# A change to a kernel

A Trainium2 kernel in raw Bass. Each change is traced through the code before it is run; then its result is given, and at the end why.

## The inputs

The reference program's inputs, by name, type and shape:

~~~text
x: float32 [8, 256, 256]
ctx_1024: float32 [8, 120, 256]
mask_1x1xSxS2_ik0: int32 [1, 1, 256, 120]
L0_xattn_w_q: float32 [256, 256]
L0_xattn_w_k: float32 [256, 256]
L0_xattn_w_v: float32 [256, 256]
L0_xattn_w_o: float32 [256, 256]
L0_ffn_gate_w: float32 [256, 64]
L0_ffn_shared_gate_w: float32 [256, 1]
L0_ffn_shared_gate_up_w: float32 [256, 1024]
L0_ffn_shared_down_w: float32 [512, 256]
L0_ffn_expert_gate_up_w: float32 [64, 256, 256]
L0_ffn_expert_down_w: float32 [64, 128, 256]
L1_xattn_W_q: float32 [256, 256]
L1_xattn_b_q: float32 [256]
L1_xattn_W_k: float32 [256, 256]
L1_xattn_b_k: float32 [256]
L1_xattn_W_v: float32 [256, 256]
L1_xattn_b_v: float32 [256]
L1_xattn_W_o: float32 [256, 256]
L1_xattn_b_o: float32 [256]
L1_ffn_gate_weight: float32 [32, 256]
L1_ffn_gate_bias: float32 [32]
L1_ffn_w_gate: float32 [32, 256, 128]
L1_ffn_w_up: float32 [32, 256, 128]
L1_ffn_w_down: float32 [32, 128, 256]
L1_ffn_shared_w_gate: float32 [256, 128]
L1_ffn_shared_w_up: float32 [256, 128]
L1_ffn_shared_w_down: float32 [128, 256]
L1_ffn_anchor_w_gate: float32 [16, 256, 64]
L1_ffn_anchor_w_up: float32 [16, 256, 64]
L1_ffn_anchor_w_down: float32 [16, 64, 256]
~~~

## The kernel

This version passes the check below. Parts that the changes do not touch are left out, as marked.

~~~python
import numpy as np
import concourse.bass as bass
from concourse import mybir
from contextlib import ExitStack
F32 = mybir.dt.float32
I32 = mybir.dt.int32
U32 = mybir.dt.uint32
ALU = mybir.AluOpType
ACT = mybir.ActivationFunctionType
AX = mybir.AxisListType
P = 128
D = 256
NT = 16
# ... lines 14 to 16 left out
ROW = 280
E0 = 64
CAP = 128
R1 = 32
NA = 16
E1 = R1 + NA
# ... lines 23 to 26 left out
Q = 4
NEW = 22
EARLY, BESIDE = 1, 3
FRONT, HELD = 4, 18
# ... lines 31 to 34 left out
DUM = R1 * SEG
SEG_A = DUM + 1
DUM_A = SEG_A + NA * SEG
# ... lines 38 to 43 left out
NU = 2 * NT
LEAD = 7
NR = 33856
def constants():
    p = np.arange(P, dtype=np.float32)[:, None]
    j = np.arange(P, dtype=np.float32)[None, :]
    t = np.arange(NT, dtype=np.float32)[None, :, None] * P + p[:, :, None]
    k = np.arange(8, dtype=np.float32)[None, None, :]
    parts = [
# ... lines 53 to 61 left out
        ("nb1", np.broadcast_to(BIG1 - P * (SEG * j + (j >= R1))[:, :E1], (P, E1))),
        ("part", p),
        ("pad", np.full((P, 8), NEG)),
        ("side", np.concatenate([(p // 32 % 2 == i) & (p % 32 // 16 == j) for i in range(2) for j in range(2)], 1)),
        ("pair", np.broadcast_to((j[:, :64] < 16) | (j[:, :64] >= 48), (P, 64))),
    ]
    at, place, cols = 0, {}, []
    for name, a in parts:
        place[name] = (at, a.shape[1])
        at += a.shape[1]
        cols.append(np.asarray(a, np.float32))
    return np.ascontiguousarray(np.concatenate(cols, 1)), place
def tile_order():
    order, anchors = list(range(AHEAD)), list(range(T1, NTL))
    for i in range(AHEAD, T1):
        order.append(i)
        if (i + 1 - AHEAD) % EVERY == 0:
            order.append(anchors.pop(0))
    return order + anchors
ORDER = tile_order()
ROUTED = ORDER.index(T1 - 1) + 1
FIRST_A = ORDER.index(T1)
def beside(i, late):
    i -= late
    m = i + FRONT if i < 0 else FRONT + i // 3
    if (i >= 0 and i % 3) or not 0 <= m < 12 * (BESIDE - EARLY):
        return None, 0
    g, m = EARLY + m // 12, m % 12
    return (("gate", "up")[m % 2], 4 * g + m // 2) if m < 8 else ("down", 4 * g + m - 8)
class Once:
    def __init__(self, engine, sems):
        self.engine, self.sems, self.had = engine, sems, {}
    def wait_ge(self, name, n):
        if n > self.had.get(name, 0):
            self.engine.wait_ge(self.sems[name], n)
            self.had[name] = n
class Chain:
    def __init__(self, sem):
        self.sem, self.n = sem, 0
    def up(self):
        self.n += 1
        return self.sem, 1
WNAMES = ["wq0", "wk0", "wv0", "wo0", "wq1", "wk1", "wv1", "wo1"]
SIGNALS = (
    ["l_c", "l_ct", "l_mask", "l_wr0", "l_s0", "l_small", "out"]
    + [f"l_x{i}" for i in range(4)] + ["l_" + n for n in WNAMES]
# ... lines 108 to 114 stand in the diff
    + ["a_own", "a_kt", "a_ln", "a_ht", "a_q", "a_ex", "a_pt", "a_rc", "a_ln2", "a_h2t", "a_d", "a_sig", "a_ew", "a_sco"]
    + ["a_ss", "a_sl", "a_at", "a_yt"]
    + ["dv", "d_ln", "d_h", "d_v", "d_cap", "d_mx", "d_pt", "d_cx", "d_x", "d_ln2", "d_hr", "d_lg", "d_sn", "d_sel", "d_ps"]
    + ["d_sum", "d_ri", "d_as", "d_add", "d_xt", "d_wc", "d_di", "d_ac", "d_kt", "d_bq", "d_xc", "d_tot", "d_pad", "d_cnt"]
    + ["d_tab", "d_xf", "d_out"]
)
def build(nc, a, out):
    place = constants()[1]
    ncst = sum(n for _, n in place.values())
    buf0 = nc.dram_tensor("buf0", [E0 * P, ROW], F32)
    buf1 = nc.dram_tensor("buf1", [(DUM_A + 1) * P, ROW], F32)
    yb0 = nc.dram_tensor("yb0", [(2048 + P) * Q, D], F32)
    yb1 = nc.dram_tensor("yb1", [2048 * 6, D], F32)
    yba = nc.dram_tensor("yba", [2048, D], F32)
    x_d = a["x"].rearrange("b s d -> (b s) d").rearrange("(n p) d -> p n d", p=P)
    out_d = out.rearrange("b s d -> (b s) d").rearrange("(n p) d -> p n d", p=P)
    with ExitStack() as ctx:
        def sb(name, shape, dt=F32):
            return ctx.enter_context(nc.sbuf_tensor(name, shape, dt))
        PS = ctx.enter_context(nc.psum_tensor("PS", [P, 8, 512], F32))
        C = sb("C", [P, ncst])
        def cst(name):
            o, n = place[name]
            return C[:, o:o + n]
        ident, upper, ones = cst("ident"), cst("upper"), cst("ones")
        X = sb("X", [P, NT, D])
        H2T = sb("H2T", [P, 2, NT * P])
        WS1 = sb("WS1", [P, 768])
        BX = sb("BX", [P, 4, ROW])
        XT = sb("XT", [P, 3, 2, P])
        SL = sb("SL", [P, 2, P])
        AC = sb("AC", [P, 3, P])
        AT = sb("AT", [P, 2, P])
        YT = sb("YT", [P, 3, D])
        DF = sb("DF", [P, 4])
        WC = sb("WC", [P, 8])
        DI = sb("DI", [P, NTL], I32)
        TE = sb("TE", [P, NTL])
        TI = sb("TI", [P, NTL], I32)
        JK = sb("JK", [P, 2, 2, 8])
        SS_ = sb("SS_", [P, 2, 512])
        AS_ = sb("AS_", [P, 4, 512])
        BO = sb("BO", [P, D])
        BQK = sb("BQK", [P, 4])
        GB = sb("GB", [P, R1])
        WR1 = sb("WR1", [P, 2, R1])
        SIG = sb("SIG", [P, NT])
# ... lines 162 to 179 left out
        Z = sb("Z", [P, ROW])
# ... lines 181 to 222 left out
        EQ = reg(12 * R1).rearrange("p (s n) -> p s n", s=2)
# ... lines 224 to 230 left out
        late = past + 768 * (HELD - 13)
# ... lines 232 to 236 left out
        SG0L = R[:, late:late + 2048].rearrange("p (c n) -> p c n", c=2)
        SD0L = R[:, late + 2048:late + 3072].rearrange("p (c n) -> p c n", c=4)
        W1 = R[:, 0:24576].rearrange("p (e n) -> p e n", e=R1)
        WA = R[:, 24576:28672].rearrange("p (l n) -> p l n", l=NA)
        WD = R[:, 28672:32768].rearrange("p (l n) -> p l n", l=NA)
        YF = R[:, 0:NT * 1536].rearrange("p (s n) -> p s n", s=NT)
        YA = R[:, 24576:24576 + NT * D].rearrange("p (s n) -> p s n", s=NT)
# ... lines 244 to 253 left out
        buf1t = buf1.rearrange("(u p) r -> u p r", p=P)
        S = {name: ctx.enter_context(nc.semaphore(name)) for name in SIGNALS}
# ... lines 256 to 277 left out
        def pause(n):
            for _ in range(n):
                yield
        def step(active):
            for g in list(active):
                if next(g, "end") == "end":
                    active.remove(g)
# ... lines 285 to 298 left out
        def waits_x(w, l, n):
            if l == 0:
                w.wait_ge(f"l_x{n // 4}", 16)
            elif n in (0, 2):
# ... lines 303 to 305 left out
        def sweep(l, main, prepare, finish, first, behind):
            active = [first] if first is not None else []
            for u in range(4 - LEAD, NU + 1):
                if (u + LEAD) % 4 == 0 and (u + LEAD) // 4 < NB:
                    active.append(prepare((u + LEAD) // 4))
                for slot in range(6):
                    main(u, slot)
                    if slot == 4 and u % 2 and 0 <= u - 2:
                        active.append(finish((u - 2) // 2, active))
                    elif u == NU and slot == 5:
                        active.append(finish(NT - 1, active))
                    step(active)
                    if u >= NU - 5 and (slot % 2 or u == NU):
                        step(active)
            active.extend(behind)
            while active:
                step(active)
        block = ctx.enter_context(nc.Block())
        @block.tensor
        def _(e):
            w = Once(e, S)
            def attention(l, behind, ready):
# ... lines 328 to 376 left out
                def scores(u):
# ... lines 378 to 381 left out
                    if l == 0:
                        w.wait_ge("d_cap", 2 * u)
                    elif u:
                        w.wait_ge("a_ex", 64 + max(1, 2 * u - 1))
# ... lines 386 to 392 left out
                def turn(u, half):
                    z = u % 3
                    w.wait_ge("a_ex", 64 * l + 2 * u + half + 1)
                    if u:
                        if l == 0:
                            w.wait_ge("a_pt", 2 * (u - 1) + half + 1)
                        elif half == 0:
# ... lines 400 to 405 left out
                def values(u):
# ... lines 407 to 427 left out
                    x.then_inc(S["s_o"], 1)
                def finish(n, active):
                    s, k = n % 4, n % 2
                    yield from pause(3)
                    pairs = [(CXT[:, k, c, :], wo[:, c, :]) for c in range(2)]
                    w.wait_ge("d_cx", 16 * l + n + 1)
                    w.wait_ge(f"l_{WNAMES[4 * l + 3]}", 16)
                    if l:
                        w.wait_ge("l_small", 128)
                        w.wait_ge("p_set", 4)
                        pairs.append((ones, BO[:, :]))
                    mm(e, bank("wo", n, sem="d_x", n=16 * l + n + 1), pairs).then_inc(S["s_wo"], 1)
                    yield from pause(11)
                    w.wait_ge("d_hr", 16 * l + n + 1)
                    tr2(e, bank("h2t", n, sem="a_h2t", n=16 * l + n + 1), HR[:, n % 6, 0:D]).then_inc(S["s_h2t"], 1)
                    yield from pause(3)
                    w.wait_ge("a_h2t", 16 * l + n + 1)
                    if l == 0:
                        w.wait_ge("l_wr0", 16)
                        m = bank("rt", n, sem="d_lg", n=n + 1)
                        mm(e, m[:, 0:65], [(H2T[:, i, n * P:n * P + P], WR0[:, i, :]) for i in range(2)]).then_inc(S["s_rt"], 1)
                        yield from pause(6)
                    else:
                        w.wait_ge("l_small", 128)
                        m = bank("rt", n, sem="a_sco", n=n + 1)
                        mm(e, m[:, 0:R1], [(H2T[:, i, n * P:n * P + P], WR1[:, i, :]) for i in range(2)]).then_inc(S["s_rt"], 1)
                        yield from pause(14)
                    wd = E1 if l else 64
                    w.wait_ge("d_sel", 16 * l + n + 1)
                    if l:
                        w.wait_ge("d_sum", 17 + n)
                    elif n:
                        w.wait_ge("d_sum", n)
                    else:
                        w.wait_ge("p_set", 1)
                    m = bank("ps", n, sem="d_ps", n=16 * l + n + 1)
                    mm(e, m[:, 0:wd], [(upper, SEL[:, s, 0:wd]), (ones, SUM[:, k, 0:wd])]).then_inc(S["s_ps"], 1)
                    done.add(n)
                    ready.add(n)
                def main(u, slot):
                    v, ahead = u - 1, 0 <= u + 1 < NU
                    if u == NU:
                        if slot == 0:
                            values(u - 2)
                        elif slot == 1:
                            turn(v, 0)
                            turn(v, 1)
                        elif slot == 3:
                            values(v)
                    elif slot == 1 and 0 <= u - 2 < NU:
                        values(u - 2)
                    elif slot == 2 and 0 <= v < NU:
                        turn(v, 0)
                    elif slot == 3:
                        if 0 <= v < NU:
                            turn(v, 1)
                        if ahead and u >= 0:
                            scores(u + 1)
# ... lines 486 to 500 left out
                def tables():
                    while NT - 1 not in done:
# ... lines 503 to 515 left out
                sweep(l, main, prepare, finish, None, behind + ([tables()] if l else []))
            def shared(l, nchunk, gate, up, down, ready, groups):
                k = nchunk * groups[0]
                for g in groups:
                    while NT - 1 not in ready:
# ... lines 521 to 523 left out
                    if l == 0:
                        w.wait_ge("l_s0", 32 if g < EARLY else 64)
                        w.wait_ge("d_cap", 64)
                        w.wait_ge("a_pt", 64)
                    else:
                        w.wait_ge("l_small", 128)
                        w.wait_ge("a_ex", 128)
# ... lines 531 to 553 left out
            def first_chunks():
# ... lines 555 to 557 left out
                w.wait_ge("d_cap", 64)
# ... lines 559 to 630 left out
            for _ in shared(0, 4, lambda c, i: SG0L[:, c, i * P:i * P + P],
# ... lines 632 to 634 left out
            def shared_behind():
                def half(g, weights):
                    w.wait_ge("l_small", 128)
                    w.wait_ge("a_h2t", 16 + 4 * g + 4)
                    w.wait_ge("a_ex", 128)
# ... lines 640 to 683 left out
            for i in range(NTL + 3):
                if i < NTL:
                    regs[i] = e.value_load(TI[0:1, ORDER[i]:ORDER[i] + 1], min_val=0, max_val=(R1 if ORDER[i] < T1 else NA) - 1)
                    turn_rows(E0 + i)
                if 0 <= i - 1 < NTL:
# ... lines 689 to 697 left out
                    for k in range(2):
                        x = e.matmul(PS[:, 2 + j % 2, 0:2 * wd], XT[:, j % 3, k, :],
                                     src[:, bass.ds(regs[j], 1), k * 2 * wd:(k + 1) * 2 * wd].rearrange("p a n -> p (a n)"),
# ... lines 701 to 708 left out
                if 0 <= i - 3 < NTL:
# ... lines 710 to 715 left out
                    left, src = (AT, W1[:, bass.ds(regs[j], 1), 512:768]) if ORDER[j] < T1 else (ATA, WD[:, bass.ds(regs[j], 1), :])
# ... lines 717 to 719 left out
        def _(e):
            w = Once(e, S)
            def clears():
# ... lines 723 to 725 left out
                for r in range(0, 64, 8):
                    e.dma_start(b0f[:, r:r + 8, :], Z[:, :].unsqueeze(1).broadcast_to([P, 8, ROW])).then_inc(S["z_b0"], 16)
                for k in range(17):
                    w.wait_ge("s_s", 2 * k + 2)
                    rs = slice(4 * k, 4 * k + 4)
                    e.dma_start(y0f[:, rs, :], Z[:, 0:D].unsqueeze(1).broadcast_to([P, 4, D])).then_inc(S["z_y0"], 16)
# ... lines 732 to 759 left out
            def e0_load(i):
                s = i % NEW
                if i < NEW:
                    w.wait_ge("s_s", 64)
                    w.wait_ge("s_o", 32)
# ... lines 765 to 773 left out
            def bx0_load(i):
# ... lines 775 to 777 left out
                elif i >= 4:
                    w.wait_ge("s_dn", 4 * EARLY)
                e.dma_start(BXS[i % NBX], buf0[i * P:i * P + P, :]).then_inc(S[f"bx{i % NBX}"], 16)
            for i in range(NT - 6, NT):
                scattered(w, 0, i)
            for i in range(4):
                bx0_load(i)
            w.wait_ge("s_dn", 4 * EARLY)
            for i in range(4, NBX):
                bx0_load(i)
            for i in range(HELD, NEW):
                e0_load(i)
            for i in range(4, 8):
                w_load(i)
            for i in range(E0 + 3):
                if i + NBX < E0:
                    bx0_load(i + NBX)
                if 0 <= i - 3 and i - 3 + NEW < E0:
                    e0_load(i - 3 + NEW)
            def yl_loads():
                all_back(w, E0 - 1)
                for n in range(3):
                    e.dma_start(YL[n % 3], yv0[n * P:n * P + P, :]).then_inc(S[f"yl{n % 3}"], 16)
                for n in range(NT):
                    if n + 3 < NT:
                        waits_x(w, 1, n)
                        e.dma_start(YL[n % 3], yv0[(n + 3) * P:(n + 4) * P, :]).then_inc(S[f"yl{n % 3}"], 16)
                waits_x(w, 1, 0)
                waits_x(w, 1, 2)
                waits_x(w, 1, NT - 1)
                w.wait_ge("s_v", 16)
                w1_load(0)
            yl_loads()
            w.wait_ge("s_s", 128)
            w.wait_ge("s_q", 32)
            w.wait_ge("s_tr", 32)
            w.wait_ge("s_o", 32 + 12)
            for g in range(1, 6):
                w1_load(g)
            w.wait_ge("s_wo", 32)
            w.wait_ge("s_o", 64)
            w.wait_ge("s_t", 128)
            for g in range(6, 8):
                w1_load(g)
            def pad(x):
# ... lines 823 to 829 stand in the diff
                r = e.value_load(TU[0:1, ORDER[i]:ORDER[i] + 1], min_val=0, max_val=DUM_A)
                if i == 0:
                    for n in range(NT - 6, NT):
# ... lines 833 to 847 stand in the diff
                g = E0 + i
                e.dma_start(BXS[g % NBX], buf1t[bass.ds(r, 1), :, :].rearrange("a p r -> (a p) r")).then_inc(
                    S[f"bx{g % NBX}"], 16)
            def yf_load(n):
                if n == 0:
                    w.wait_ge("s_y", E0 + ROUTED)
                    all_back(w, E0 + ROUTED - 1)
                e.dma_start(YF[:, 2 * n:2 * n + 2, :], yv1p[:, 2 * n:2 * n + 2, :]).then_inc(S[f"w1_{n}"], 16)
            for i in range(NBX):
                bx1_load(i)
            for i in range(NTL + 3):
                if i + NBX < NTL:
                    bx1_load(i + NBX)
                if 10 <= i < 42 and i % 4 == 2:
                    pad(R1 + (i - 10) // 4)
                n = i - ROUTED - 3
                if 0 <= n < NB:
                    yf_load(n)
            w.wait_ge("s_y", E0 + NTL)
            all_back(w, E0 + NTL - 1)
            for g in range(4):
                e.dma_start(YA[:, 4 * g:4 * g + 4, :], yva[:, 4 * g:4 * g + 4, :]).then_inc(S[f"ya{g}"], 16)
        @block.gpsimd
        def _(e):
            w = Once(e, S)
            e.memset(Z[:, :], 0.0).then_inc(S["p_z"], 1)
            e.memset(VAR, 0.0).then_inc(S["p_va"], 1)
            e.memset(SUM[:, :, :], 0.0).then_inc(S["p_set"], 1)
# ... lines 876 to 912 stand in the diff
                e.indirect_dma_start(
                    out=yb[:, :], out_offset=bass.IndirectOffsetOnAxis(ap=DI[:, i - E0:i - E0 + 1].bitcast(U32), axis=0),
                    in_=YTS[result(i)[0]], in_offset=None, bounds_check=bound, oob_is_err=False).then_inc(
                        S[f"yt{result(i)[0]}"], 16)
            def add_back(i):
                w.wait_ge("a_yt", i + 1)
                w.wait_ge("d_di", i + 1)
                if i >= Q:
                    slot, n = result(i - Q)
                    w.wait_ge(f"yt{slot}", 16 * n)
                e.indirect_dma_start(
                    out=yb0[:, :], out_offset=bass.IndirectOffsetOnAxis(ap=DI[:, i:i + 1].bitcast(U32), axis=0),
                    in_=YTS0[result(i)[0]], in_offset=None, bounds_check=(2048 + P) * Q - 1,
                    oob_is_err=True, compute_op=ALU.add).then_inc(S[f"yt{result(i)[0]}"], 16)
            w.wait_ge("z_y0", 16 * 17)
            for i in range(E0):
                add_back(i)
            def y_add():
                for n in range(NT):
                    if n not in (0, 2):
                        yl = YL[n % 3]
                        w.wait_ge(f"yl{n % 3}", 16 * (n // 3 + 1))
                        e.tensor_tensor(yl[:, 0:512], yl[:, 0:512], yl[:, 512:1024], ALU.add).then_inc(*py.up())
                        w.wait_ge("p_y", py.n)
                        e.tensor_tensor(yl[:, 0:256], yl[:, 0:256], yl[:, 256:512], ALU.add).then_inc(*py.up())
# ... lines 938 to 953 stand in the diff
        @block.scalar
        def _(e):
            w = Once(e, S)
            own = Chain(S["a_own"])
            e.preload_act_table_set("natural_log_exp_and_others")
            w.wait_ge("p_z", 1)
            for u in (DUM, DUM_A):
                e.dma_start(buf1[u * P:u * P + P, :], Z[:, :]).then_inc(S["z_dum"], 16)
            def attention(l, behind, ready):
                def rstd(s, m, sem):
                    ve, rs = NW[:, s, 0, 0:m], NW[:, s, 1, 0:m]
                    e.activation(ve, ve, ACT.Ln).then_inc(*own.up())
                    w.wait_ge("a_own", own.n)
                    e.activation(rs, ve, ACT.Exp, scale=-0.5).then_inc(S[sem], 1)
                def keys_in(half, odd):
                    w.wait_ge("s_kt", 4 * l + half + 1)
                    src = PS[:, key_bank(l, 0, half), 0:480].rearrange("p (b k) -> p b k", b=4)
                    for side in range(2 * odd, 2 * odd + 2):
                        dst = KALL[:, odd, 0, 4 * half:4 * half + 4, side % 2, :]
                        if l == 0:
                            w.wait_ge("l_c", 16)
                            e.activation(dst, src, ACT.Copy, scale=cst("side")[:, side:side + 1]).then_inc(S["a_kt"], 1)
                        else:
                            w.wait_ge("d_bq", 2)
                            e.activation(dst, src, ACT.Identity, bias=BKM[:, side:side + 1],
                                         scale=cst("side")[:, side:side + 1]).then_inc(S["a_kt"], 1)
                def spread(b):
                    w.wait_ge("d_ln", 8 * l + b + 1)
                    rstd(b % 2, 2, "a_ln")
                def rows_in(b, i):
                    w.wait_ge("s_tr", 16 * l + 2 * b + i + 1)
                    if b > 1:
                        w.wait_ge("s_q", 16 * l + 2 * b - 2)
                    e.copy(HT[:, b % 2, :, i * P:i * P + P], two(misc(l, "ht", 2 * b + i))).then_inc(S["a_ht"], 1)
                def queries_in(b, c):
                    w.wait_ge("s_q", 16 * l + 2 * b + c + 1)
                    if b > 1:
                        w.wait_ge("s_s", 64 * l + 8 * (b - 1))
                    if l == 0:
                        e.activation(QT[:, b % 2, c, :], misc(l, "q", b, c), ACT.Copy, scale=0.25).then_inc(S["a_q"], 1)
                    else:
                        w.wait_ge("d_bq", 2)
# ... lines 996 to 1022 left out
                def exps(u, half):
                    z = u % 3
                    src = SM[:, z, 4 * half:4 * half + 4, :] if l == 0 else ps_scores(l, u, half)
                    w.wait_ge("d_mx", 64 * l + 2 * u + half + 1)
# ... lines 1027 to 1031 left out
                    x.then_inc(S["a_ex"], 1)
                def turned(u, half):
                    r = 2 * (u % 2) + half
                    w.wait_ge("s_t", 64 * l + 2 * u + half + 1)
                    if u > 1:
                        w.wait_ge("s_o", 32 * l + u - 1)
                    e.copy(PT[0:SK, r, :, :], PS[0:SK, 3 + half, :].rearrange("p (h t) -> p h t", h=4)).then_inc(S["a_pt"], 1)
                def rest(n):
                    s = n % 2
                    w.wait_ge("s_o", 32 * l + 2 * n + 2)
# ... lines 1042 to 1046 left out
                def finish(n, active):
                    s, hr = n % 4, HR[:, n % 6, :]
                    yield from pause(9)
                    w.wait_ge("d_ln2", 16 * l + n + 1)
                    rstd(2 + n % 2, 1, "a_ln2")
                    yield from pause(7)
                    w.wait_ge("s_h2t", 16 * l + n + 1)
                    if l:
                        w.wait_ge("s_gu", 16)
                    e.copy(H2T[:, :, n * P:n * P + P], two(misc(l, "h2t", n))).then_inc(S["a_h2t"], 1)
                    yield
                    scattered(w, l, n - 6)
                    e.copy(hr[:, 264:272], cst("d1" if l else "d0")[:, 8 * n:8 * n + 8]).then_inc(S["a_d"], 1)
                    if l == 0:
                        yield from pause(4)
                        w.wait_ge("d_lg", n + 1)
                        e.activation(SIG[:, n:n + 1], SIG[:, n:n + 1], ACT.Exp, scale=-1.0).then_inc(S["a_sig"], 1)
                        yield from pause(2)
                        w.wait_ge("d_sn", n + 1)
                        e.activation(EW8[:, s, :], M8[:, s, :], ACT.Exp, bias=SC1[:, s, 0:1],
                                     accum_out=SC1[:, s, 1:2]).then_inc(S["a_ew"], 1)
                    else:
                        yield from pause(2)
                        w.wait_ge("s_rt", 16 + n + 1)
                        e.activation(T1_[:, s, 0:R1], misc(l, "rt", n)[:, 0:R1], ACT.Exp, scale=-1.0).then_inc(S["a_sco"], 1)
                    ready.add(n)
                def main(u, slot):
                    here, v = 0 <= u < NU, u - 1
                    if u == NU:
                        if slot == 2:
                            turned(v, 0)
                            if l == 0:
                                turned(v, 1)
                        elif slot == 4:
                            rest(NT - 1)
                        return
                    if slot == 1 and here and l:
                        exps(u, 0)
                    elif slot == 2 and here and l == 0:
                        exps(u, 0)
                    elif slot == 3:
                        if 0 <= v < NU:
                            turned(v, 0)
                        if here and l:
                            exps(u, 1)
                    elif slot == 4:
                        if 0 <= v < NU and l == 0:
                            turned(v, 1)
                        if here and l == 0:
                            exps(u, 1)
                    if slot == 2 and u % 2 and 0 <= u - 2 < NU:
                        rest((u - 3) // 2)
                sweep(l, main, prepare, finish, None, behind)
# ... lines 1100 to 1106 stand in the diff
                    while NT - 1 not in ready:
                        yield
                    for i in range(nchunk):
                        ws = k % 2
                        yield from pause(3)
                        w.wait_ge("s_gu", (0, 16)[l] + k + 1)
                        if k > 1:
                            w.wait_ge("d_as", (0, 16)[l] + k - 1)
                        e.activation(SS_[:, ws, :], PS[:, gu_bank(l, k), :], ACT.Silu).then_inc(S["a_ss"], 1)
                        k += 1
                        yield from pause(3)
                    yield from pause(12)
            ready0 = set()
            attention(0, [shared(0, 4, ready0, range(EARLY))], ready0)
            def yt_out(i):
                j = i if i < E0 else i - E0
                w.wait_ge("s_y", i + 1)
                w.wait_ge("d_wc", i + 1)
                slot, n = result(i)
                if n > 1:
                    w.wait_ge(f"yt{slot}", 16 * (n - 1))
                if slot > 2:
                    w.wait_ge("s_dn", 4 * EARLY if i < E0 else 32)
                e.activation((YTS0 if i < E0 else YTS)[slot], PS[:, 4 + j % 2, 0:256], ACT.Copy, scale=WC[:, j % 8:j % 8 + 1]).then_inc(
                    S["a_yt"], 1)
            for i in range(-FRONT, E0 + 3):
                if 0 <= i - 1 < E0:
                    j = i - 1
                    w.wait_ge("s_g", j + 1)
                    if j > 1:
                        w.wait_ge("d_ac", j - 1)
                    e.activation(SL[:, j % 2, :], PS[:, 2 + j % 2, 0:P], ACT.Silu).then_inc(S["a_sl"], 1)
                what, k = beside(i, 1)
                if what == "up":
                    w.wait_ge("s_gu", k + 1)
                    w.wait_ge("d_as", k - 1)
                    e.activation(SS_[:, k % 2, :], PS[:, 6, :], ACT.Silu).then_inc(S["a_ss"], 1)
                if 0 <= i - 3 < E0:
                    yt_out(i - 3)
            for _ in shared(0, 4, ready0, range(BESIDE, 4)):
                pass
            e.preload_act_table_set("natural_log_exp_and_others")
            def shared_behind():
                def gate(g):
                    w.wait_ge("s_gu", 16 + g + 1)
                    w.wait_ge("d_as", 16 + g - 1)
                    e.activation(SS_[:, g % 2, :], PS[:, 2 * (g % 2), :], ACT.Silu).then_inc(S["a_ss"], 1)
                yield from pause(18)
                gate(0)
# ... lines 1156 to 1172 stand in the diff
            def wa_load(g):
# ... lines 1174 to 1179 stand in the diff
            for i in range(NTL + 3):
                if 22 <= i < 46 and i % 3 == 1:
                    wa_load((i - 22) // 3)
                if 10 <= i < 42 and i % 4 == 0:
                    pad(R1 + 8 + (i - 12) // 4)
                if 0 <= i - 1 < NTL:
                    j, wd = i - 1, width(i - 1)
                    w.wait_ge("s_g", E0 + j + 1)
                    if j > 1:
                        w.wait_ge("d_ac", E0 + j - 1)
                    e.activation(SL[:, j % 2, 0:wd], PS[:, 2 + j % 2, 0:wd], ACT.Silu).then_inc(S["a_sl"], 1)
                if 0 <= i - 2 < NTL:
                    j, wd = i - 2, width(i - 2)
                    w.wait_ge("s_t2", j + 1)
                    if j > 1:
                        w.wait_ge("s_y", E0 + j - 1)
                    e.copy((AT if ORDER[j] < T1 else ATA)[0:wd, j % 2, :], PS[0:wd, 6 + j % 2, 0:P]).then_inc(S["a_at"], 1)
                if 0 <= i - 3 < NTL:
                    yt_out(E0 + i - 3)
            for g in range(4):
                w.wait_ge("d_out", g + 1)
                e.dma_start(out_d[:, 4 * g:4 * g + 4, :], X[:, 4 * g:4 * g + 4, :]).then_inc(S["out"], 16)
            w.wait_ge("out", 64)
        @block.vector
        def _(e):
            w = Once(e, S)
            dv = Chain(S["dv"])
            pos_done = set()
            def attention(l, route, rows, behind, ready):
                def values_in(b):
                    m = misc(l, "v", b)[0:SK, :].rearrange("p (g e d) -> p g e d", g=8, e=2)
                    w.wait_ge("s_v", 8 * l + b + 1)
                    if l == 0:
                        w.wait_ge("p_va", 1)
                        e.tensor_copy(VAQ[0:SK, b, :, 0:4:3, :], m).then_inc(S["d_v"], 1)
                    else:
                        w.wait_ge("s_o", 32)
                        e.tensor_tensor(VAQ[0:SK, b, :, 0:4:3, :], m, BV[0:SK, :].rearrange("p (g e d) -> p g e d", g=8, e=2),
                                        ALU.add).then_inc(S["d_v"], 1)
                def cap_values():
                    w.wait_ge("l_mask", 16)
                    e.tensor_scalar(MF, MSK, 0.0, None, ALU.is_equal).then_inc(*dv.up())
# ... lines 1222 to 1269 left out
                for _ in prepare(0):
# ... lines 1271 to 1276 left out
                def cap(u, half):
# ... lines 1278 to 1281 left out
                    e.scalar_tensor_tensor(
                        out=SM[:, z, 4 * half:4 * half + 4, :], in0=ps_scores(l, u, half), scalar=-1.0e9,
                        in1=CAPM[:, n % 2, :].unsqueeze(1).broadcast_to([P, 4, SK]),
                        op0=ALU.max, op1=ALU.min).then_inc(S["d_cap"], 1)
                def highest(u, half):
                    z, hs = u % 3, slice(4 * half, 4 * half + 4)
                    if l == 0:
                        w.wait_ge("d_cap", 2 * u + half + 1)
                    else:
                        w.wait_ge("s_s", 64 + 2 * u + half + 1)
                    if u > 2:
                        w.wait_ge("a_ex", 64 * l + 2 * (u - 3) + half + 1)
                    e.tensor_reduce(MX[:, z, hs], ps_scores(l, u, half) if l else SM[:, z, hs, :], AX.X, ALU.max,
                                    negate=True).then_inc(S["d_mx"], 1)
                def turned(u):
                    w.wait_ge("s_t", 64 + 2 * u + 2)
                    if u > 1:
                        w.wait_ge("s_o", 32 + u - 1)
                    e.tensor_copy(PT[0:SK, 2 * (u % 2) + 1, :, :], PS[0:SK, 4, :].rearrange("p (h t) -> p h t", h=4)).then_inc(
                        S["d_pt"], 1)
                def divide(n):
                    s = n % 2
                    w.wait_ge("a_rc", 16 * l + n + 1)
                    w.wait_ge("s_o", 32 * l + 2 * n + 2)
# ... lines 1306 to 1308 left out
                def finish(n, active):
                    gs = 2 + n % 2
                    yield from pause(5)
                    w.wait_ge("s_wo", 16 * l + n + 1)
                    e.tensor_tensor(X[:, n, :], misc(l, "wo", n), X[:, n, :], ALU.add).then_inc(S["d_x"], 1)
                    yield
                    yield from stats([n], gs)
                    w.wait_ge("a_ln2", 16 * l + n + 1)
                    scattered(w, l, n - 6)
                    e.tensor_scalar(HR[:, n % 6, 0:D], X[:, n, :], MV[:, gs, 0, 0:1], NW[:, gs, 1, 0:1],
                                    ALU.subtract, ALU.mult).then_inc(S["d_hr"], 1)
                    yield from pause(8)
                    yield from route(n)
                    yield from pause(1 if l else 0)
                    yield from rows(n)
                    ready.add(n)
                def main(u, slot):
                    here, v = 0 <= u < NU, u - 1
                    if u == NU:
                        if slot == 2 and l:
                            turned(v)
                        elif slot == 5:
                            divide(NT - 1)
                        return
                    if slot == 0 and here:
                        cap(u, 0) if l == 0 else highest(u, 0)
                    elif slot == 1 and here and l == 0:
                        cap(u, 1)
                    elif slot == 2 and here:
                        highest(u, 0 if l == 0 else 1)
                    elif slot == 3 and here and l == 0:
                        highest(u, 1)
                    elif slot == 4:
                        if 0 <= v < NU and l:
                            turned(v)
                        if 0 <= u - 2 < NU and u % 2:
                            divide((u - 3) // 2)
                sweep(l, main, prepare, finish, None, behind)
            def shared(l, nchunk, ready, add, groups):
                k = nchunk * groups[0]
                for g in groups:
                    while NT - 1 not in ready:
# ... lines 1351 to 1461 left out
            for i in range(-FRONT, E0 + 3):
# ... lines 1463 to 1478 left out
                elif what == "down":
# ... lines 1480 to 1482 left out
            def y_add(n):
                yl = YL[n % 3]
                w.wait_ge(f"yl{n % 3}", 16 * (n // 3 + 1))
                e.tensor_tensor(yl[:, 0:512], yl[:, 0:512], yl[:, 512:1024], ALU.add).then_inc(*dv.up())
                w.wait_ge("dv", dv.n)
                e.tensor_tensor(yl[:, 0:256], yl[:, 0:256], yl[:, 256:512], ALU.add).then_inc(*dv.up())
                w.wait_ge("dv", dv.n)
                w.wait_ge("d_add", 4 * BESIDE)
                e.tensor_tensor(X[:, n, :], X[:, n, :], yl[:, 0:256], ALU.add).then_inc(S["d_xc"], 1)
# ... lines 1492 to 1497 left out
            def route1(n):
                s, z = n % 4, n % 2
                hr = HR[:, n % 6, :]
                sco, scb, mk = T1_[:, s, 0:R1], T2_[:, s, 0:R1], KEY[:, s, 0:40]
                idf, gs = hr[:, 256:264], GS[:, s, 0:10]
                yield
                e.tensor_copy(mk[:, R1:40], cst("pad")[:, 0:8]).then_inc(*dv.up())
# ... lines 1505 to 1541 left out
                e.scalar_tensor_tensor(
                    out=mk[:, 0:R1].rearrange("p (g k) -> p g k", g=4),
# ... lines 1544 to 1566 left out
                e.tensor_tensor(SEL[:, s, 0:R1], RP[:, s, 16:16 + R1], mk[:, 0:R1], ALU.not_equal).then_inc(*dv.up())
# ... lines 1568 to 1572 left out
                e.tensor_tensor(eq, idf[:, 0:6].unsqueeze(2).broadcast_to([P, 6, R1]),
                                cst("iota")[:, 0:R1].unsqueeze(1).broadcast_to([P, 6, R1]), ALU.is_equal).then_inc(*dv.up())
# ... lines 1575 to 1577 left out
                e.tensor_scalar(SEL[:, s, R1:E1], cst("iota")[:, 0:NA], SC1[:, s, 4:5], None, ALU.is_equal).then_inc(
# ... lines 1579 to 1584 left out
                e.tensor_tensor(eq, eq, sco.unsqueeze(1).broadcast_to([P, 6, R1]), ALU.mult).then_inc(*dv.up())
                t = dv.n
                e.tensor_scalar(idf[:, 6:7], SC1[:, s, 4:5], float(R1), None, ALU.add).then_inc(*dv.up())
# ... lines 1588 to 1614 left out
            def rows1(n):
                if n == NT - 1:
# ... lines 1617 to 1660 left out
            def tables():
                while NT - 1 not in pos_done:
# ... lines 1663 to 1670 left out
                two_ = ((slice(0, R1), R1 - 1, 0, DUM), (slice(R1, E1), NA - 1, SEG_A, DUM_A))
                for es, top, lowest, dummy in two_:
# ... lines 1673 to 1678 left out
                for i, (es, top, lowest, dummy) in enumerate(two_):
# ... lines 1680 to 1685 left out
                for i, (es, top, lowest, dummy) in enumerate(two_):
# ... lines 1687 to 1698 left out
                e.tensor_scalar(TE[:, T1:NTL], m[:, T1:NTL], float(R1), None, ALU.add).then_inc(*dv.up())
# ... lines 1700 to 1702 left out
            y_add(0)
            last_gated(2)
            last_gated(3)
            y_add(2)
# ... lines 1707 to 1737 left out
            for n in range(NTL + 3 - ROUTED - 6, NT):
                yf_add(n)
            for g in range(4):
                ns = slice(4 * g, 4 * g + 4)
                w.wait_ge(f"ya{g}", 16)
# ... lines 1743 to 1751 left out
def kernel(**inputs):
# ... lines 1753 to 1756 left out
    arrays = {
# ... lines 1758 to 1775 left out
        "wd": np.pad(g["L1_ffn_anchor_w_down"].transpose(1, 0, 2), ((0, 64), (0, 0), (0, 0))),
# ... lines 1777 to 1787 left out
~~~

## The check

Each version is built for the chip and then run in the instruction-level simulator with its race detector on. The run must end, and the outputs must be finite and agree with the reference within bounds. A version can fail by a data race, a semaphore race, a deadlock, NaN or inf, wrong values, a read of memory that it has not written, or a refusal by the build. The simulator fills memory that was never written with NaN and refuses most reads of bytes that still belong to an earlier tile. The race detector takes semaphore waits and drains, with what follows from them, as order. Queue order serves between TensorE's matmuls and transposes, except in the row-tile case below; on another engine it does not order a compute instruction's write after an earlier compute instruction's read, whatever the distance. It also counts as data races, when nothing orders them, two engines on one PSUM bank and 32-partition quadrant, reads included; two matmuls from different row tiles of one tiling mode into one bank and quadrant; and two Pool instructions in which different Q7 cores both read or both write the same 16 partitions, the cores being counted from each operand's start partition. A wait on an engine's compute instruction covers its earlier compute instructions. Most reads of SBUF or PSUM bytes last written under another tensor's name are refused, padding included.

## Change 1, to the kernel above

~~~diff
--- before.py
+++ after.py
@@ -108,7 +108,7 @@
     + [f"sc{i}" for i in range(6)] + ["z_b0", "z_y0", "z_dum"]
     + [f"ew{i}" for i in range(NEW // 2)] + [f"bx{i}" for i in range(NBX)] + [f"yt{i}" for i in range(NYT)]
     + [f"yl{i}" for i in range(3)] + [f"w1_{i}" for i in range(8)] + ["wa"]
-    + ["pad_s", "pad_t", "pad_a", "pad_b"] + [f"ya{i}" for i in range(4)]
+    + ["pad_s", "pad_t", "pad_a", "pad_b", "pad_c"] + [f"ya{i}" for i in range(4)]
     + ["p_z", "p_va", "p_set", "p_y", "p_xc", "p_at"]
     + ["s_kt", "s_tr", "s_q", "s_v", "s_s", "s_t", "s_o", "s_wo", "s_h2t", "s_rt", "s_ps"]
     + ["s_gu", "s_dn", "s_ta", "s_g", "s_t2", "s_y", "s_tot", "s_tab"]
@@ -823,7 +823,7 @@
                 w.wait_ge("d_pad", 1)
                 r = e.value_load(PAD[0:1, x:x + 1], min_val=0, max_val=DUM_A * P)
                 e.dma_start(buf1[bass.ds(r, P), :], Z[:, :]).then_inc(S["pad_s"], 16)
-            for x in range(4):
+            for x in range(8):
                 pad(x)
             def bx1_load(i):
                 w.wait_ge("d_tab", 1)
@@ -833,15 +833,17 @@
                         scattered(w, 1, n)
                     w.wait_ge("z_dum", 32)
                 if i == 0:
-                    w.wait_ge("pad_s", 16 * 4)
-                elif i == 4:
+                    w.wait_ge("pad_s", 16 * 8)
+                elif i == 8:
                     w.wait_ge("pad_t", 16 * 4)
-                elif i == 8:
+                elif i == 12:
                     w.wait_ge("pad_a", 16 * 8)
-                elif i == 16:
-                    w.wait_ge("pad_b", 16 * 16)
+                elif i == 20:
+                    w.wait_ge("pad_b", 16 * 8)
+                elif i == 28:
+                    w.wait_ge("pad_c", 16 * 4)
                 elif i == FIRST_A:
-                    w.wait_ge("pad_s", 16 * 12)
+                    w.wait_ge("pad_s", 16 * 16)
                     w.wait_ge("pad_a", 16 * 16)
                 w.wait_ge("s_ta", E0 + max(0, i - NBX + 1))
                 w.wait_ge("d_wc", E0 + max(0, i - NBX + 1))
@@ -876,37 +878,27 @@
             e.memset(R8[:, :, :, :], NEG).then_inc(S["p_set"], 1)
             e.memset(GS[:, :, :], NEG).then_inc(S["p_set"], 1)
             e.memset(BO[:, :], 0.0).then_inc(S["p_set"], 1)
+            def values_before(l, n, k):
+                late = ((9, 26, 26), (10, 27, 28), (11, 28, 29), (12, 30, 31)) if l == 0 else \
+                    ((10, 28, 29), (11, 30, 31), (12, 31, 32))
+                for tile, one, two_ in late:
+                    if n == tile:
+                        return two_ if k > 3 else one
+                return min(NU, 2 * n + 8 + l + k // 4)
             def scatter(l, n):
                 w.wait_ge("d_ri", 16 * l + n + 1)
                 w.wait_ge("a_d", 16 * l + n + 1)
                 if l == 0:
                     w.wait_ge("z_b0", 16 * 8)
                 for k in range(K1 if l else K0):
-                    keep_pace(l)
+                    w.wait_ge("s_o", NU * l + values_before(l, n, k))
                     e.indirect_dma_start(
                         out=(buf1 if l else buf0)[:, :], out_offset=bass.IndirectOffsetOnAxis(
                             ap=RI[:, n % 6, k:k + 1].bitcast(U32), axis=0),
                         in_=HR[:, n % 6, :], in_offset=None,
                         bounds_check=((DUM_A + 1) if l else E0) * P - 1, oob_is_err=False).then_inc(S[f"sc{n % 6}"], 16)
-                    yield from pause(1 + k % 2)
-            at_now = [0, 0]
-            def main(u, slot):
-                at_now[:] = [u, slot]
-            def keep_pace(l):
-                u, slot = at_now
-                if 0 <= u < NU:
-                    if l == 0:
-                        w.wait_ge(("d_cap", "d_cap", "d_mx", "d_mx", "a_ex", "a_ex")[slot], 2 * u + (1, 2, 1, 2, 2, 2)[slot])
-                    else:
-                        w.wait_ge(("d_mx", "a_ex", "d_mx", "a_ex", "a_ex", "a_ex")[slot], 64 + 2 * u + (1, 1, 2, 2, 2, 2)[slot])
-            def finish_of(l):
-                def finish(n, active):
-                    yield from pause(38 if l else 30)
-                    yield from scatter(l, n)
-                return finish
-            def nothing(*_):
-                yield
-            sweep(0, main, nothing, finish_of(0), None, [])
+            for n in range(NT):
+                scatter(0, n)
             def put_back(i, yb, bound):
                 w.wait_ge("a_yt", i + 1)
                 w.wait_ge("d_di", i + 1)
@@ -938,16 +930,17 @@
                         w.wait_ge("p_y", py.n)
                         w.wait_ge("d_add", 16 if n >= 4 * BESIDE else 4 * BESIDE)
                         e.tensor_tensor(X[:, n, :], X[:, n, :], yl[:, 0:256], ALU.add).then_inc(S["p_xc"], 1)
-                    yield from pause(4)
             py = Chain(S["p_y"])
-            sweep(1, main, nothing, finish_of(1), y_add(), [])
+            y_add()
+            for n in range(NT):
+                scatter(1, n)
             w.wait_ge("s_gu", 20)
             w.wait_ge("s_dn", 32)
             e.memset(ATA[64:128, :, :], 0.0).then_inc(S["p_at"], 1)
             w.wait_ge("d_pad", 1)
-            for x in range(16, 32):
+            for x in range(28, 32):
                 r = e.value_load(PAD[0:1, x:x + 1], min_val=0, max_val=DUM_A * P)
-                e.dma_start(buf1[bass.ds(r, P), :], Z[:, :]).then_inc(S["pad_b"], 16)
+                e.dma_start(buf1[bass.ds(r, P), :], Z[:, :]).then_inc(S["pad_c"], 16)
             for i in range(NTL):
                 yb, bound = (yb1, 2048 * 6 - 1) if ORDER[i] < T1 else (yba, 2047)
                 put_back(E0 + i, yb, bound)
@@ -1100,7 +1093,8 @@
             def pad(x):
                 w.wait_ge("d_pad", 1)
                 r = e.value_load(PAD[0:1, x:x + 1], min_val=0, max_val=DUM_A * P)
-                e.dma_start(buf1[bass.ds(r, P), :], Z[:, :]).then_inc(S["pad_t" if x < 8 else "pad_a"], 16)
+                e.dma_start(buf1[bass.ds(r, P), :], Z[:, :]).then_inc(
+                    S["pad_t" if x < 12 else "pad_b" if 20 <= x < 28 else "pad_a"], 16)
             def shared(l, nchunk, ready, groups):
                 k = nchunk * groups[0]
                 for g in groups:
@@ -1156,17 +1150,17 @@
                 yield
                 gate(1)
                 yield from pause(14)
-                for x in range(4, 8):
+                for x in range(8, 12):
                     pad(x)
                 yield
                 gate(2)
                 yield from pause(2)
-                for x in range(8, 12):
+                for x in range(12, 16):
                     pad(x)
                 yield from pause(5)
                 gate(3)
                 yield
-                for x in range(12, 16):
+                for x in range(16, 20):
                     pad(x)
             ready1 = set()
             attention(1, [shared_behind()], ready1)
@@ -1174,6 +1168,8 @@
                 ls = slice(2 * g, 2 * g + 2)
                 e.dma_start(WA[:, ls, :], a["wa"][:, ls, :]).then_inc(S["wa"], 16)
                 e.dma_start(WD[:, ls, :], a["wd"][:, ls, :]).then_inc(S["wa"], 16)
+            for x in range(20, 28):
+                pad(x)
             w.wait_ge("s_wo", 32)
             w.wait_ge("d_tab", 1)
             w.wait_ge("d_ri", 32)
~~~

### Trace

1. Hunks, in order.
- Semaphore list: `pad_c` is added.
- SP: `pad(x)` covers 0..7 instead of 0..3, all on `pad_s`.
- `bx1_load`: waits become `pad_s` 128 at i=0, `pad_t` 64 at 8, `pad_a` 128 at 12, `pad_b` 128 at 20, `pad_c` 64 at 28. At FIRST_A they are `pad_s` 256 and `pad_a` 256.
- Pool: the sweep, `keep_pace` and the pauses go. `scatter` waits on `s_o` through `values_before`. `y_add()` runs whole before the layer 1 scatters. Pool pads shrink to 28..31 on `pad_c`.
- ACT: `pad` picks `pad_t` for x<12, `pad_b` for 20..27, else `pad_a`. The attention-side pads become 8..11, 12..15 and 16..19. A new loop issues 20..27 after attention 1.

2. Is each pad issued exactly once? SP issues 0..7, ACT 8..19 and 20..27, Pool 28..31. The SP loop `pad(R1 + (i - 10) // 4)` at i=10,14,...,38 gives 32..39. The ACT loop `pad(R1 + 8 + (i - 12) // 4)` at i=12,16,...,40 gives 40..47. All 48 appear once.

3. Totals by semaphore:
- `pad_s`: 8+8 = 16 DMAs, 256.
- `pad_t`: 4 DMAs, 64.
- `pad_a`: 12..19 and 40..47, 16 DMAs, 256.
- `pad_b`: 8 DMAs, 128.
- `pad_c`: 4 DMAs, 64.

Every threshold is reachable, and the FIRST_A waits equal the full totals. The old SP total was 4+8 = 12, which matches the replaced constant.

4. Do the thresholds cover the right rows? Before FIRST_A, `ORDER[i]` is i. If every expert owns at least one tile, tile i belongs to an expert no higher than i. Tiles 0..7 need pads 0..7, 8..11 need up to 11, 12..19 up to 19, 20..27 up to 27, and 28 on up to 31. The waits match. The table construction is left out, so an empty expert cannot be examined here.

5. Are partial waits unambiguous? `pad_s` ≥128 at i=0 sits in SP's own order before the loop that issues pad 32, so only pads 0..7 can contribute. `pad_t`, `pad_b` and `pad_c` are each waited at their full totals. The remaining partial wait is `pad_a` ≥128 at i=12, with 16 DMAs eventually on that semaphore.

6. Which increments can reach `pad_a` before that wait passes? The intended eight are pads 12..19. The ninth, pad 40, is issued by ACT at the top of its loop trip i=12, ahead of that trip's `s_g` wait. ACT has by then finished trip 11, so it has seen:
- `s_g` ≥ E0+11 (j=10);
- `s_t2` ≥ 10 (j=9);
- `s_y` ≥ E0+9 from `yt_out(E0+8)`.

7. Do those waits imply that SP passed `bx1_load(12)`? PE trip i calls `turn_rows(E0 + i)` and then does the gate product of tile i-1. Hence `s_g` E0+11 comes from PE trip 11, after `turn_rows(E0 + 11)`. That needs tile 11's rows, so at most `bx1_load(11)` is known. PE uses tile 12's rows only in its trip 12. The bodies of `turn_rows` and the vector loop are left out, but the printed indices give neither a reason to reach tile 12.

8. Could NBX change this? With NBX above 12, load 12 is in the SP prologue; otherwise it is in the loop. Either way SP executes loads 0..11, then stops at `w.wait_ge("pad_a", 16 * 8)`. PE and ACT can progress through their trips 0..11 while SP stands there. Nothing in ACT trips 0..11 requires SP to have moved on.

9. Are pads 12..19 otherwise known complete before pad 40 goes out? ACT never waits on `pad_a`. SP's previous waits are on `pad_s` and `pad_t`. ACT queue order does not help: the Trainium skill's DMA page says completion is not FIFO per issuing engine, and that two DMAs in flight sharing one semaphore can let a threshold pass on the later DMA's increments. So part of pad 40's 16 may substitute for part of pad 12's, and load 12 could read unpadded rows.

10. The replaced arrangement makes a useful comparison. There `pad_a` ≥128 stood at i=8. ACT's pad 40 came after `s_g` for tile 10, whose rows SP loaded after passing that wait. Pad 40 was therefore ordered after the wait. Moving the threshold from tile 8 to tile 12 removes that chain, while the ACT loop still starts at trip 12.

11. Can the Pool rewrite hang? A layer 0 scatter for n waits at most `min(NU, 2n+8+k//4)`, or the special values up to 31. HR slot reuse first demands scatter n in the finish of tile n+6, appended at u=2n+15, when PE has issued about 2n+14 value products. For n=0 that is 8 or 9 against 14. For n=8 in layer 1, it is 32+25 or 26 against about 32+30. For n=9 it is 26 in layer 0 and 27 or 28 in layer 1, with its consumer at u=NU. No cycle appears.

12. Does `y_add()` before all layer 1 scatters block? It waits on `yl*`, `p_y` and `d_add`. `d_add` ≤16 comes from layer 0 shared work, and SP refills YL after `waits_x(w, 1, n)`. None printed requires a layer 1 scatter. With the only printed `yield` of each removed, `y_add` and `scatter` execute as plain calls.

13. Do removed `keep_pace` waits leave Pool accesses bare? Scatters keep `d_ri`, `a_d` and `z_b0`, which cover their sources and target. The `ATA` memset keeps `s_gu` 20 and `s_dn` 32 and follows `s_o` 64, later than the old `d_mx`/`a_ex` paces.

14. Other new instructions: ACT pads 20..27 use the same `value_load` and HWDGE copy from `Z`, after `d_pad`. Pool pads use SWDGE as before. Operands are legal; no space grows.

15. Weighing: the Pool ordering and pad totals hold. The fault expected first is the partial `pad_a` wait of step 6, which pad 40 can help meet because ACT reaches trip 12 without load 12. The stale-row read behind it is only a possible consequence, whereas the ambiguous wait exists in the ordering itself. A semaphore race is forecast; the residual doubt is an unseen link in the omitted vector or PE lines.

Verdict before the run: it fails with a semaphore race (chance of passing: 20 in 100).

### Result

The version failed with a semaphore race.

~~~text
SemaphoreRace: Activation (I-17766) increments semaphore 166:pad_a from 128 to 144 and is not ordered after SP (I-10688)'s wait for it >= 128, which can be met by Activation (I-17448) (incremented it to 16), Activation (I-17462) (incremented it to 32), Activation (I-17476) (incremented it to 48), Activation (I-17490) (incremented it to 64), Activation (I-17507) (incremented it to 80), Activation (I-17521) (incremented it to 96), Activation (I-17535) (incremented it to 112), Activation (I-17549) (incremented it to 128) and also by Activation (I-17462) (incremented it to 32), Activation (I-17476) (incremented it to 48), Activation (I-17490) (incremented it to 64), Activation (I-17507) (incremented it to 80), Activation (I-17521) (incremented it to 96), Activation (I-17535) (incremented it to 112), Activation (I-17549) (incremented it to 128) and this update: on hardware the wait may pass a
~~~

## Trying a fix

Steps 6 to 9 found it. Activation (I-17766), raising `pad_a` from 128 to 144, is pad 40; SP (I-10688) waits for 128 at load 12. The message is cut. Pads 40 to 47 need a semaphore whose earlier wait precedes them: `pad_t`, waited for at load 8.

~~~diff
--- before.py
+++ after.py
@@ -845,5 +845,5 @@
                 elif i == FIRST_A:
                     w.wait_ge("pad_s", 16 * 16)
-                    w.wait_ge("pad_a", 16 * 16)
+                    w.wait_ge("pad_t", 16 * 12)
                 w.wait_ge("s_ta", E0 + max(0, i - NBX + 1))
                 w.wait_ge("d_wc", E0 + max(0, i - NBX + 1))
@@ -1095,5 +1095,5 @@
                 r = e.value_load(PAD[0:1, x:x + 1], min_val=0, max_val=DUM_A * P)
                 e.dma_start(buf1[bass.ds(r, P), :], Z[:, :]).then_inc(
-                    S["pad_t" if x < 12 else "pad_b" if 20 <= x < 28 else "pad_a"], 16)
+                    S["pad_t" if x < 12 or x >= R1 else "pad_b" if 20 <= x < 28 else "pad_a"], 16)
             def shared(l, nchunk, ready, groups):
                 k = nchunk * groups[0]
~~~

Now `pad_a` totals 128, waited for in full at load 12. `pad_t` totals 192: 64 from pads 8 to 11, 128 from pads 40 to 47. Pad 40 follows `s_g` for tile 10, whose load follows the `pad_t` wait at load 8, and FIRST_A waits for all 192. No semaphore is added. The remaining risk is a second fault hidden in the Pool rewrite, where left-out memory overlays may have relied on the old pacing; the printed waits appear to cover it. Chance of passing: 84 in 100.

The patched version passed the check.

The run confirms the cure; the patched version was not run on a chip. `pad_a` is now awaited at its full total, while `pad_t` keeps a partial wait at load 8 that is safe because pad 40 is ordered behind it (order behind the landing of pads 8 to 11 would serve too); that tile 10's gate product needs its load rests on the left-out `turn_rows`. Nothing of the change is given up. A semaphore for pads 40 to 47 alone would not depend on that order. Neither hunk was tested alone.

## Why change 1 failed

The deciding rule is stated in the Trainium skill's page on DMA: of two DMAs in flight on one semaphore, the later one's increments can meet a threshold before the earlier one has landed. Before the change the eight-DMA wait stood at `elif i == 8:`, ahead of loads that ACT's progress to tile 10 required. A chip could thus load tile rows of `buf1` before a pad DMA arrives; that consequence is not run.

The trace in hindsight. Steps 6 and 7 decided it, and step 10 gives the old protection correctly.

Step 4 rested on an unseen table construction, and step 7 on left-out bodies of `turn_rows` and the vector loop; the message confirms that no unseen link orders pad 40 behind the wait at load 12. The patched version keeps the Pool rewrite, so the doubts of steps 11 to 13 are settled for the simulator. The stale-row read of step 9 was not reported; the shared `pad_a` count behind it is gone in the patched version.

To carry over. When a partial-count wait on a DMA semaphore moves to a later loop trip, find the increments beyond that count and check, trip by trip, that each is still ordered behind the wait or behind the increments that the wait counts.
